# A change to a kernel

A Trainium2 kernel in raw Bass. Each change is traced through the code before it is run; then its result is given, and at the end why.

## The inputs

The reference program's inputs, by name, type and shape:

~~~text
x: float32 [1250, 768]
src: int32 [41250]
dst: int32 [41250]
L0_gnn_Wsrc: float32 [2, 768, 768]
L0_gnn_bsrc: float32 [2, 768]
L0_gnn_Wdst: float32 [2, 768, 768]
L0_gnn_bdst: float32 [2, 768]
L0_gnn_attn: float32 [2, 8, 96]
L0_gnn_ln_w: float32 [2, 768]
L0_gnn_ln_b: float32 [2, 768]
L0_gnn_on_w: float32 [768]
L0_gnn_on_b: float32 [768]
L0_mix_W_qkv: float32 [768, 2304]
L0_mix_b_qkv: float32 [2304]
L0_mix_W_out: float32 [768, 768]
L0_mix_b_out: float32 [768]
L0_ffn_in_weight: float32 [384, 768]
L0_ffn_in_bias: float32 [384]
L0_ffn_out_weight: float32 [384, 768]
~~~

## The kernel

This version passes the check below. Parts that the changes do not touch are left out, as marked.

~~~python
from contextlib import ExitStack, contextmanager
import concourse.bass as bass
from concourse import mybir
F32, BF16, I32 = mybir.dt.float32, mybir.dt.bfloat16, mybir.dt.int32
ALU, ACT, AX = mybir.AluOpType, mybir.ActivationFunctionType, mybir.AxisListType
P = 128
N, D, E = 1250, 768, 41250
LAYERS, H = 2, 8
HD = D // H
NT = -(-N // P)
FULL = N // P
LAST = N - FULL * P
KC = D // P
HALF = D // 2
# ... lines 15 to 25 left out
S = 32
# ... lines 27 to 37 left out
BANK = 512
# ... lines 39 to 57 left out
def allocator(nc, ctx):
    def sb(name, shape, dtype=F32):
        return ctx.enter_context(nc.sbuf_tensor(name, shape, dtype))
# ... lines 61 to 80 left out
class Norm:
# ... lines 82 to 94 left out
    def vector(self, dve, data, gain=None, offset=None):
        with dve.Fori(0, NT) as t:
            for half in range(2):
                dve.bn_stats(rows_of(self.stats, t * 2 + half),
                             rows_of(data[:, :, half * HALF:(half + 1) * HALF], t)).then_inc(self.stats_done, 1)
# ... lines 100 to 246 left out
def persistent(nc, sb):
    def dram(name, shape, dtype=F32):
        return nc.dram_tensor(name, shape, dtype).ap()
    return dict(
        nc=nc,
        ident=sb("ident", [P, P]),
# ... lines 253 to 281 left out
BANKS = 4
# ... lines 283 to 311 left out
def attend(layer, ahead, sums, table, local_rows, run_flags, src_index, dst_local, first_dst, still_first, block_of, sum_of,
           iota_row, split_of, ident, head_rows, quarter_mask, dst_rows, sems, nc, **_):
    with ExitStack() as ctx:
        def sb(name, shape, dtype=F32):
            return ctx.enter_context(nc.sbuf_tensor(f"{name}_{layer}", shape, dtype))
        def psum(name):
            return ctx.enter_context(nc.psum_tensor(f"{name}_{layer}", [P, BANK], F32))
# ... lines 319 to 335 left out
        turned = [psum(f"at_turned{c}") for c in range(BANKS)]
# ... lines 337 to 349 left out
        with nc.Block() as block:
# ... lines 351 to 393 left out
            def _(act):
                def bend(m, b, c, first=False):
# ... lines 396 to 398 left out
                    act.activation(relu[c][:], turned[chunk(b, c)][:], ACT.Relu, scale=attn_size[:, c:c + 1]).then_inc(bent, 1)
# ... lines 400 to 441 left out
            def _(pe):
                def turn_chunk(m, b, round, at, c):
# ... lines 444 to 447 left out
                    for j in range(G):
                        into = turned[chunk(b, c)][:, j * P:(j + 1) * P]
                        pe.matmul(into, dst_rows[:, bass.ds(at[j], 1), c * P:(c + 1) * P].rearrange("p o d -> p (o d)"),
                                  place[b][:, j * P:(j + 1) * P], start=True, stop=False)
                        last = pe.matmul(into, rows[b][:, j, c * P:(c + 1) * P], ident[:],
                                         is_transpose=True, start=False, stop=True)
                    last.then_inc(turned_done, 1)
                def turn_linear(m):
                    pe.wait_ge(linear_ready, m + 1)
                    pe.wait_ge(scanned, m * SCANS + (SCANS - 1))
                    pe.matmul(heads[:, 0:P], linear[:].rearrange("p j r -> p (j r)"), ident[:], is_transpose=True, start=True, stop=False)
# ... lines 459 to 468 left out
                def turn_back(m):
                    pe.wait_ge(weights_ready, m * EXPS + EXPS)
                    pe.wait_ge(scanned, m * SCANS + (SCANS + 3))
                    pe.transpose(back[:, 0:P], shifted[:], ident[:]).then_inc(turned_back, 1)
# ... lines 473 to 641 left out
assert CUT <= BANK
def load_and_mix(keep, x, src, dst, W_qkv, b_qkv, nodes_t, kv, wq, q_bias, wq_loaded, q_bias_loaded, nc, nodes, ident, iota_p, node_of, iota_row,
                 row_valid, head_mask, head_rows, quarter_mask, src_pad, dst_pad, unsorted, **_):
    with ExitStack() as ctx:
# ... lines 646 to 653 left out
        here, after, falls = sb("mx_here", [EP, ER]), sb("mx_after", [EP, ER]), sb("mx_falls", [EP, ER])
        count, ones = sb("mx_count", [EP, 1]), sb("mx_ones", [EP, P])
        shift = sb("mx_shift", [P, NT])
        turned = ctx.enter_context(nc.psum_tensor("mx_turned", [P, 2 * BANK], F32))
        key_ps = ctx.enter_context(nc.psum_tensor("mx_key_ps", [P, 2, BANK], F32))
        value_ps = ctx.enter_context(nc.psum_tensor("mx_value_ps", [P, 2, BANK], F32))
        kv_ps = ctx.enter_context(nc.psum_tensor("mx_kv_ps", [P, 2, BANK], F32))
        falls_ps = kv_ps[:, 0, BANK - 1:BANK]
# ... lines 662 to 670 left out
        with nc.Block() as block:
            @block.sync
            def _(sp):
# ... lines 674 to 676 left out
                def load_w(s):
                    for half in range(2):
                        at = (s + 1) * D + half * HALF
                        sp.dma_start(w[s][:, :, half * HALF:(half + 1) * HALF],
                                     W_qkv[:, at:at + HALF].rearrange("(c p) n -> p c n", p=P)).then_inc(w_loaded[s][half], 16)
# ... lines 682 to 694 left out
            def _(pool):
                pool.memset(ident[:], 0.0).then_inc(made, 1)
                pool.memset(row_valid[:], 1.0).then_inc(made, 1)
                pool.wait_ge(made, 2)
                pool.affine_select(out=ident[:], in_=ident[:], compare_op=ALU.not_equal, fill=1.0, base=0,
# ... lines 700 to 712 left out
            def _(act):
# ... lines 714 to 719 left out
                def copy_turned(t):
                    act.wait_ge(turned_done, t + 1)
                    act.activation(nodes_t[:, :, t * P:(t + 1) * P], turned[:, 0:D].rearrange("p (c n) -> p c n", c=KC), ACT.Copy).then_inc(turned_copied, 1)
# ... lines 723 to 745 left out
            def _(pe):
                def turn(t):
# ... lines 748 to 750 left out
                    for c in range(KC):
                        last = pe.transpose(turned[:, c * P:(c + 1) * P], nodes[:, t, c * P:(c + 1) * P], ident[:])
                    last.then_inc(turned_done, 1)
                def product(t, s, ps, taken, done):
                    if t:
                        pe.wait_ge(taken, t)
                    for half in range(2):
                        if t == 0:
                            pe.wait_ge(w_loaded[s][half], 16)
                        for c in range(KC):
                            last = pe.matmul(ps[:, half, 0:HALF], nodes_t[:, c, t * P:(t + 1) * P], w[s][:, c, half * HALF:(half + 1) * HALF],
# ... lines 762 to 789 left out
            def _(dve):
# ... lines 791 to 798 left out
                def measure(g):
                    first, n = PARTS[g]
                    dve.wait_ge(x_loaded[g], 16 if first + n <= FULL else 32)
                    for t in range(n):
                        for half in range(2):
                            dve.bn_stats(norms[g].stats[:, 2 * t + half, :], nodes[:, first + t, half * HALF:(half + 1) * HALF]).then_inc(stats_done, 1)
# ... lines 805 to 809 left out
                def make_masks():
                    dve.wait_ge(made, 4)
                    dve.tensor_reduce(head_mask[:], by_head(ident[:]), AX.XY, ALU.add).then_inc(masked, 1)
                    quarters = ident[:].rearrange("p (j a m) -> p j a m", j=QS, m=HM)[:, :, 0:HH, :]
# ... lines 814 to 824 left out
                def tile(t):
                    b = t % 2
                    dve.wait_ge(key_done, t + 1)
                    step(dve.tensor_tensor(key[:].rearrange("p (s d) -> p s d", s=2), key_ps[:, :, 0:HALF],
# ... lines 829 to 833 left out
                    for half in range(2):
                        at = D + half * HALF
                        step(dve.tensor_tensor(value[b][:, half * 3:half * 3 + 3, 0:P],
                                               value_ps[:, half, 0:HALF].rearrange("p (a d) -> p a d", a=3),
                                               kv_bias[:, at:at + HALF].rearrange("p (a d) -> p a d", a=3), ALU.add))
# ... lines 839 to 871 left out
def mix_queries_out_and_index(keep, ahead, Wsrc, W_qkv, nodes_t, kv, wq, q_bias, wq_loaded, q_bias_loaded, out_loads, x, dst, w_out, out_bias, offset, out_loaded, mixed_t, x_mix, nc, ident, iota_p, node_of, split_of, iota_row, src_index,
                      dst_local, first_dst, still_first, block_of, sum_of, src_pad, dst_pad, local_rows, global_rows, run_flags, block_list, **_):
    with ExitStack() as ctx:
        sb = allocator(nc, ctx)
        room = sb("mx_room", [P, 6 * BANK])
        total = [room[:, b * D:(b + 1) * D] for b in range(ROWS)]
        low, high, query = ([room[:, (2 * k + b) * BANK:(2 * k + b + 1) * BANK] for b in range(2)] for k in range(3))
        pair_kv, pair_sum = sb("mx_pair_kv", [P, PAIRS, P]), sb("mx_pair_sum", [P, PAIRS, P])
        den, minus_bias = sb("mx_den", [P, BANK]), sb("mx_minus_bias", [P, PAIRS])
        before = sb("ix_before", [1, 1])
# ... lines 882 to 901 left out
        banks = ctx.enter_context(nc.psum_tensor("mx_banks", [P, 8, BANK], F32))
# ... lines 903 to 915 left out
        with nc.Block() as block:
# ... lines 917 to 977 left out
            def _(pe):
                def tile(t, between=None):
# ... lines 980 to 982 left out
                    for half in range(2):
                        if half and between:
                            between()
                        for c in range(KC):
                            last = pe.matmul(out_ps[t % 2][:, half, 0:HALF], mixed_t[:, c, t * P:(t + 1) * P], w_out[:, c, half * HALF:(half + 1) * HALF],
# ... lines 988 to 1017 left out
                def turn_lists():
                    pe.wait_ge(cols_ready, 2)
                    for c in range(COLS):
                        for k, what in enumerate((rows[:, c, 0, :], local[:, c, :])):
                            pe.transpose(ps[:, 1 + k, c * P:(c + 1) * P], what, ident[:]).then_inc(summed, 1)
# ... lines 1023 to 1035 left out
            def _(dve):
# ... lines 1037 to 1049 left out
                def add_tile(t):
# ... lines 1051 to 1055 left out
                    dve.tensor_tensor(halves, out_ps[t % 2][:, :, 0:HALF], halves, ALU.add).then_inc(summed_up, 1)
# ... lines 1057 to 1248 left out
        pool, low = step.engine, kind * self.width
        high = low + self.parts[part][1]
        var, spread, rstd = self.var[:, low:high], self.spread[:, part + kind, low:high], self.rstd[:, part + kind, low:high]
        step(pool.tensor_scalar(var, spread, 1.0 / D, LN_EPS, ALU.mult, ALU.add))
        step(pool.tensor_tensor(rstd, var, self.exponent[:, low:high], ALU.pow))
        pool.sem_inc(self.rooted, 1)
class Settle:
    def __init__(self, nc, sb, psum, name, layer, sums, nodes, ident, ln_w, ln_b, norms, spare_ps=None, spared=0):
        self.spare_ps, self.spared = spare_ps, spared
        self.norms, self.parts = norms, norms.parts
        self.layer, self.sums, self.nodes, self.ident, self.ln_w, self.ln_b = layer, sums, nodes, ident, ln_w, ln_b
        self.gain, self.offset = sb(name + "_gain", [P, D]), sb(name + "_offset", [P, D])
        self.mean = [sb(f"{name}_mean{b}", [P, D]) for b in range(2)]
        self.bent = [sb(f"{name}_bent{b}", [P, D]) for b in range(2)]
        self.junk = sb(name + "_junk", [P, D])
        self.inverse = sb(name + "_inverse", [P, H])
        self.moved_ps = psum
        (self.loaded, self.moved, self.order, self.averaged, self.below, self.exp_done, self.lifted, self.settled, self.centred, self.squared,
         self.shrunk, self.finished) = (nc.alloc_semaphore(f"{name}_{s}") for s in (
             "loaded", "moved", "order", "averaged", "below", "exp_done", "lifted", "settled", "centred", "squared", "shrunk", "finished"))
    def target(self, t):
        return self.spare_ps if self.spare_ps is not None and t < self.spared and t % 2 else self.moved_ps
    def load(self, sp):
        sp.dma_start(self.gain[:], self.ln_w[self.layer:self.layer + 1, :].broadcast_to([P, D])).then_inc(self.loaded, 16)
        sp.dma_start(self.offset[:], self.ln_b[self.layer:self.layer + 1, :].broadcast_to([P, D])).then_inc(self.loaded, 16)
    def move(self, pe, t):
        if t >= (2 if self.spare_ps is not None and t < self.spared else 1):
            pe.wait_ge(self.averaged, t - 1 if self.spare_ps is not None and t < self.spared else t)
        for k in range(HH):
            for m in range(HM):
                for q in range(QS):
                    last = pe.matmul(self.target(t)[q * S:(q + 1) * S, k, m * HW:(m + 1) * HW], self.ident[:, m * S:(m + 1) * S],
                                     self.sums[:, q * NT + t, k * HW:(k + 1) * HW], start=True, stop=True)
        last.then_inc(self.moved, 1)
    def heads(self, ap):
        return ap.rearrange("p (k m d) -> p k m d", k=HH, m=HM)
    def take(self, step, t):
        dve = step.engine
        dve.wait_ge(self.moved, t + 1)
        if t:
            dve.wait_ge(self.averaged, t)
        inverse = self.inverse[:].rearrange("p (k m) -> p k m", k=HH)
        step(dve.tensor_scalar(inverse, self.target(t)[:, :, HD:HM * HW:HW], TINY, None, ALU.max))
        step(dve.reciprocal(inverse, inverse))
        if t > 1:
            dve.wait_ge(self.below, t - 1)
            dve.wait_ge(self.lifted, t - 1)
        dve.tensor_tensor(self.heads(self.mean[t % 2][:]), self.target(t)[:, :, 0:HM * HW].rearrange("p k (m d) -> p k m d", m=HM)[:, :, :, 0:HD],
                          inverse.unsqueeze(3).broadcast_to([P, HH, HM, HD]), ALU.mult).then_inc(self.averaged, 1)
    def bend(self, act, t):
        act.wait_ge(self.averaged, t + 1)
        if t > 1:
            act.wait_ge(self.settled, t - 1)
        act.activation(self.bent[t % 2][:], self.mean[t % 2][:], ACT.Relu, scale=-1.0).then_inc(self.below, 1)
        act.wait_ge(self.below, t + 1)
        act.activation(self.bent[t % 2][:], self.bent[t % 2][:], ACT.Exp, scale=-1.0).then_inc(self.exp_done, 1)
    def lift(self, dve, t):
        dve.wait_ge(self.averaged, t + 1)
        dve.scalar_tensor_tensor(self.nodes[:, t, :], self.mean[t % 2][:], 0.0, self.nodes[:, t, :], ALU.max, ALU.add).then_inc(self.lifted, 1)
    def add(self, dve, t):
        dve.wait_ge(self.exp_done, t + 1)
        dve.wait_ge(self.lifted, t + 1)
        dve.scalar_tensor_tensor(self.nodes[:, t, :], self.bent[t % 2][:], -1.0, self.nodes[:, t, :], ALU.add, ALU.add,
                                 accum_out=self.norms.total_of(t)).then_inc(self.settled, 1)
        dve.wait_ge(self.settled, t + 1)
        dve.tensor_scalar(self.norms.centre_of(t), self.norms.total_of(t), -1.0 / D, None, ALU.mult).then_inc(self.centred, 1)
    def square(self, act, t):
        act.wait_ge(self.centred, t + 1)
        if t:
            act.wait_ge(self.squared, t)
        act.activation(self.junk[:], self.nodes[:, t, :], ACT.Square, bias=self.norms.centre_of(t), accum_out=self.norms.spread_of(t)).then_inc(self.squared, 1)
    def shrink(self, dve, t):
        dve.wait_ge(self.squared, t + 1)
        dve.scalar_tensor_tensor(self.nodes[:, t, :], self.nodes[:, t, :], self.norms.centre_of(t), self.gain[:], ALU.add, ALU.mult).then_inc(self.shrunk, 1)
    def close(self, dve, t, total=None):
        dve.wait_ge(self.shrunk, t + 1)
        self.norms.ready(dve, t)
        dve.scalar_tensor_tensor(self.nodes[:, t, :], self.nodes[:, t, :], self.norms.rstd_of(t), self.offset[:], ALU.mult, ALU.add,
                                 accum_out=total).then_inc(self.finished, 1)
TURN_PARTS = ((0, 1), (1, 2), (3, 2), (5, 2), (7, 2), (9, 1))
# ... lines 1329 to 1334 stand in the diff
    return ap.rearrange("p (g x) -> p g x", x=H * QUAD)[:, :, half * H * QUAD // 2:(half + 1) * H * QUAD // 2]
def turnover(layer, ahead, Wsrc, bsrc, Wdst, bdst, attn, ln_w, ln_b, sums, dst_rows, worn, index_ready, place_ready, local_loaded, gathered, nc, ident, split_of, local_rows, nodes, table, head_mask,
             src_index, run_flags, global_rows, **_):
    with ExitStack() as ctx:
        sb = allocator(nc, ctx)
        name = f"pr{layer}"
        room = sums[:].rearrange("p s d -> p (s d)")[:, 0:KC * D]
        w_src, bias = ahead.w_src, [sb(f"{name}_b{s}", [P, D]) for s in range(2)]
        if layer:
            w_dst = room.rearrange("p (c n) -> p c n", c=KC)
            node_t = [sb(f"{name}_node_t{b}", [P, KC, P])[:] for b in range(2)]
        else:
            w_dst = sb(name + "_w_dst", [P, KC, D])[:]
            node_t = [turned_nodes(sums)[:, :, t * P:(t + 1) * P] for t in range(NT)]
        attn_lin, prod = sb(name + "_attn_lin", [P, D]), sb(name + "_prod", [P, D])
        src_row = [ahead.room[:, KC * D + b * TX:KC * D + (b + 1) * TX] for b in range(2)]
        parts = [sb(f"{name}_parts{b}", [P, SPLIT, D], BF16) for b in range(2)]
        turned = ctx.enter_context(nc.psum_tensor(name + "_turned", [P, 2 * BANK], F32))
        ps = [ctx.enter_context(nc.psum_tensor(f"{name}_ps{b}", [P, 2, BANK], F32)) for b in range(2)]
        moved_ps = ctx.enter_context(nc.psum_tensor(name + "_moved_ps", [P, 2, BANK], F32))
        (dst_w_loaded, attn_loaded, attn_ready, bias_loaded, turned_done, node_t_ready, product_done, product_taken, row_ready, order,
         split_ready, split_done, ones_made) = (nc.alloc_semaphore(f"{name}_{s}") for s in (
             "dst_w_loaded", "attn_loaded", "attn_ready", "bias_loaded", "turned_done", "node_t_ready", "product_done",
             "product_taken", "row_ready", "order", "split_ready", "split_done", "ones_made"))
        row_stored, parts_moved = ([nc.alloc_semaphore(f"{name}_{s}{b}") for b in range(2)] for s in ("row_stored", "parts_moved"))
        settle = Settle(nc, sb, moved_ps, f"se{layer}", layer - 1, sums, nodes, ident, ln_w, ln_b, RowNorms(nc, sb, name + "_norms", TURN_PARTS, 1), ps[1], 3) if layer else None
        dst_row = settle.junk if layer else sb(name + "_dst_row", [P, D])
        attn_rows_loaded, attn_turned, ends_loaded, fresh, rest_cleared, sums_cleared = (nc.alloc_semaphore(f"{name}_{s}") for s in (
            "attn_rows_loaded", "attn_turned", "ends_loaded", "fresh", "rest_cleared", "sums_cleared"))
        MOVES = QS * 16
        held = KC * D if layer else NT * D
        flat = sums[:].rearrange("p s d -> p (s d)")
        def buffer(i):
            return node_t[i % len(node_t)]
        with nc.Block() as block:
            @block.gpsimd
            def _(pool):
                for signal in worn:
                    pool.sem_clear(signal)
                pool.sem_inc(fresh, 1)
                step = Link(pool, settle.norms.order) if settle else None
                def scale(turn):
                    pool.wait_ge(settle.squared, sum(TURN_PARTS[turn]))
                    settle.norms.scales(step, turn)
                if settle:
                    step(pool.memset(settle.norms.exponent[:], -0.5))
                    scale(0)
                    scale(1)
                for c in range(KC):
                    pool.dma_start(ahead.attn_rows[c:c + 1, :], attn.rearrange("l h d -> (l h d)")[layer * D:(layer + 1) * D]
                                 .rearrange("(h c g r) -> c g h r", c=KC, g=HK // QUAD, r=QUAD)[c:c + 1]).then_inc(attn_rows_loaded, 16)
                for j in range(G):
                    quarter, first, last = slice(j * S, (j + 1) * S), 1 + j * NM * P, (j + 1) * NM * P
                    pool.dma_start(ahead.cont_b[quarter], run_flags[0:1, j, 0:1].broadcast_to([S, 1])).then_inc(ends_loaded, 16)
                    for k, at in enumerate((first, last)):
                        pool.dma_start(ahead.ends[quarter, k:k + 1], global_rows[at:at + 1].rearrange("(o e) -> o e", o=1).broadcast_to([S, 1])).then_inc(ends_loaded, 16)
                if settle:
                    for turn in range(2, TURNS - 1):
                        scale(turn)
                    pool.wait_ge(settle.moved, NT)
                    scale(TURNS - 1)
                pool.memset(flat[:, held:], 0.0).then_inc(rest_cleared, 1)
                for b in range(2):
                    pool.wait_ge(row_stored[b], 16 * NT // 2)
                pool.wait_ge(product_done, 2 * NT)
                pool.wait_ge(index_ready, UNROLL)
                for b in range(2):
                    for j in range(G):
                        pool.sem_inc(rest_cleared, 1)
                        pool.indirect_dma_start(ahead.rows[b][:, j, :], None, table,
                                                bass.IndirectOffsetOnAxis(ahead.index[b][:, j:j + 1], 0)).then_inc(gathered[b], 16)
                if settle:
                    pool.wait_ge(product_done, 4 * NT)
                    pool.memset(flat[:, 0:held], 0.0).then_inc(sums_cleared, 1)
                else:
                    for t in range(NT):
                        pool.wait_ge(product_done, 2 * (NT + t + 1))
                        pool.memset(node_t[t], 0.0).then_inc(sums_cleared, 1)
            @block.sync
            def _(sp):
# ... lines 1415 to 1426 left out
                if settle:
# ... lines 1428 to 1430 left out
                    load_w(w_dst, Wdst, dst_w_loaded)
                    for t in range(5, NT):
                        store(t)
                else:
                    load_w(w_dst, Wdst, dst_w_loaded)
# ... lines 1436 to 1449 left out
            def _(act):
                def copy_turned(i):
# ... lines 1452 to 1454 left out
                    act.activation(buffer(i), turned[:, 0:D].rearrange("p (c n) -> p c n", c=KC), ACT.Copy).then_inc(node_t_ready, 1)
# ... lines 1456 to 1466 left out
                    settle.bend(act, 0)
                    settle.square(act, 0)
                    settle.bend(act, 1)
                    for turn in range(TURNS):
                        first, second, third = (turned_in(turn + k) for k in range(3))
                        copy_turned(first[0])
                        if turn == 0:
                            scale_attn()
                        for t in second[1:2]:
                            settle.bend(act, t)
                        for t in first[1:2]:
                            copy_turned(t)
                        for t in second:
                            settle.square(act, t)
                        for t in third[0:1]:
                            settle.bend(act, t)
                    copy_turned(NT)
                else:
                    scale_attn()
                for t in range(NT):
                    if settle and t + 1 < NT:
                        copy_turned(NT + t + 1)
                    split(t)
                act.wait_ge(split_done, 2 * SPLIT * NT)
                for q in range(QS // 2, QS):
                    act.dma_start(dst_rows[:, NT - 1 + q * NT, :], parts[(NT - 1) % 2][q * S:(q + 1) * S, :, :]).then_inc(parts_moved[(NT - 1) % 2], 16)
            @block.tensor
            def _(pe):
                def turn_tile(i):
                    t = i % NT
                    if settle and i < NT:
                        pe.wait_ge(settle.finished, t + 1)
                    if i:
                        pe.wait_ge(node_t_ready, i)
                    for c in range(KC):
                        last = pe.transpose(turned[:, c * P:(c + 1) * P], nodes[:, t, c * P:(c + 1) * P], ident[:])
                    last.then_inc(turned_done, 1)
                def product(i, w, between=None):
                    if settle:
                        pe.wait_ge(node_t_ready, i + 1)
                    if i > 1:
                        pe.wait_ge(product_taken, i - 1)
                    if settle and i == 1:
                        pe.wait_ge(settle.averaged, settle.spared)
                    for half in range(2):
                        if half and between:
                            between()
                        for c in range(KC):
                            last = pe.matmul(ps[i % 2][:, half, 0:HALF], buffer(i)[:, c, :], w[:, c, half * HALF:(half + 1) * HALF],
                                             start=c == 0, stop=c == KC - 1)
                        last.then_inc(product_done, 1)
                def first_pass(turn):
                    coming = turned_in(turn)
                    turn_tile(coming[0])
                    if turn == 0:
                        settle.move(pe, MOVED_FIRST)
                        pe.wait_ge(ahead.w_loaded, 16 * (layer + 1))
                    for n, t in enumerate(coming):
                        def between():
                            if n == 0:
                                for u in coming[1:2]:
                                    turn_tile(u)
                                if turn + 1 == TURNS:
                                    turn_tile(NT)
                            if t + MOVED_FIRST + 1 < NT:
                                settle.move(pe, t + MOVED_FIRST + 1)
                        product(t, w_src, between)
                if settle:
                    for t in range(MOVED_FIRST):
                        settle.move(pe, t)
                    for turn in range(TURNS):
                        first_pass(turn)
                else:
                    pe.wait_ge(ahead.w_loaded, 16 * (layer + 1))
                    for t in range(NT):
                        product(t, w_src)
                pe.wait_ge(dst_w_loaded, 16)
                pe.wait_ge(attn_rows_loaded, 16 * KC)
                pe.transpose(moved_ps[:, 0, 0:KC], ahead.attn_rows[:], ident[0:KC, 0:KC]).then_inc(attn_turned, 1)
                for t in range(NT):
# ... lines 1547 to 1552 stand in the diff
                def add_bias(i, row, offset, ready=()):
                    for half in range(2):
                        heads = slice(half * H // 2, (half + 1) * H // 2)
                        dve.wait_ge(product_done, 2 * i + half + 1)
                        step(dve.tensor_tensor(by_head(row[:, 0:D])[:, heads], ps[i % 2][:, half, 0:HALF].rearrange("p (h g r) -> p h g r", h=H // 2, r=QUAD),
                                               offset[:, half * HALF:(half + 1) * HALF].rearrange("p (h g r) -> p h g r", h=H // 2, r=QUAD), ALU.add))
                        for signal in ready:
                            dve.sem_inc(signal, 1)
                    dve.sem_inc(product_taken, 1)
                def source(t):
                    row = src_row[t % 2]
                    if t > 1:
                        dve.wait_ge(row_stored[t % 2], 16 * (t // 2))
                    add_bias(t, row, bias[0])
                    step(dve.tensor_tensor(prod[:], row[:, 0:D], attn_lin[:], ALU.mult))
                    step(dve.tensor_reduce(row[:, D + 1::QUAD], by_head(prod[:]), AX.XY, ALU.add))
                    dve.sem_inc(row_ready, 1)
                def destination(t):
                    add_bias(NT + t, dst_row, bias[1], (split_ready,))
                    for s in range(SPLIT - 1):
                        for half in range(2):
                            dve.wait_ge(split_done, 2 * (SPLIT * t + s) + half + 1)
                            rest = heads_half(dst_row[:], half)
                            step(dve.tensor_tensor(rest, rest, heads_half(parts[t % 2][:, s, :], half), ALU.subtract))
                            dve.sem_inc(split_ready, 1)
                    dve.wait_ge(split_done, 2 * (SPLIT * t + SPLIT))
                def turn_attn():
                    size, sign, turned_attn = ahead.attn_size, ahead.attn_sign, moved_ps[:, 0, 0:KC]
                    dve.wait_ge(attn_turned, 1)
                    step(dve.tensor_scalar(size[:], turned_attn, -1.0, None, ALU.mult))
                    step(dve.tensor_tensor(size[:], turned_attn, size[:], ALU.max))
                    step(dve.tensor_scalar(sign[:], turned_attn, 0.0, None, ALU.is_ge))
                    step(dve.tensor_scalar(sign[:], sign[:], 2.0, -1.0, ALU.mult, ALU.add))
                    for from_, c in JOINED:
                        step(dve.tensor_tensor(ahead.pair_sign[:, c:c + 1], sign[:, from_:from_ + 1], sign[:, c:c + 1], ALU.mult))
                    for c in range(KC):
                        step(dve.tensor_scalar(ahead.sign_mask[:, c, :], head_mask[:], sign[:, c:c + 1], 1.0 - SLOPE, ALU.mult, ALU.mult))
                for b in range(2):
                    dve.memset(src_row[b][:, D:TX], 1.0).then_inc(ones_made, 1)
                dve.wait_ge(ones_made, 2)
                if settle:
                    def take(t):
                        settle.take(settling, t)
                        settle.lift(dve, t)
                    take(0)
                    take(1)
                    settle.add(dve, 0)
                    dve.wait_ge(settle.loaded, 32)
                    for turn in range(TURNS + 1):
                        behind, closing, coming, later = (turned_in(turn + k) for k in (-1, 0, 1, 2))
                        for t in closing:
                            settle.shrink(dve, t)
                            settle.close(dve, t)
                        for t in coming[1:2]:
                            take(t)
                        if turn == 1:
                            dve.wait_ge(bias_loaded, 32)
                            dve.wait_ge(attn_ready, 1)
                        for t in behind[0:1]:
                            source(t)
                        for t in coming:
                            settle.add(dve, t)
                        for t in behind[1:2]:
                            source(t)
                        for t in later[0:1]:
                            take(t)
                else:
                    dve.wait_ge(bias_loaded, 32)
                    dve.wait_ge(attn_ready, 1)
                    for t in range(NT):
                        source(t)
                destination(0)
                dve.wait_ge(fresh, 1)
                for b in range(UNROLL):
                    dve.tensor_copy(ahead.index[b][:], rows_of(src_index, b)).then_inc(index_ready, 1)
                destination(1)
                turn_attn()
                destination(2)
                for b in range(2):
                    dve.wait_ge(local_loaded[b], 16)
# ... lines 1633 to 1637 left out
def finish(on_w, in_weight, in_bias, out_weight, out, ln_w, ln_b, sums, nc, ident, nodes, x_mix, **_):
    with ExitStack() as ctx:
# ... lines 1640 to 1650 left out
        turned = ctx.enter_context(nc.psum_tensor("fi_turned", [P, 2 * BANK], F32))
        hidden_ps = [ctx.enter_context(nc.psum_tensor(f"fi_hidden_ps{b}", [P, BANK], F32)) for b in range(2)]
        out_ps = ctx.enter_context(nc.psum_tensor("fi_out_ps", [P, 2, BANK], F32))
        moved_ps = ctx.enter_context(nc.psum_tensor("fi_moved_ps", [P, 2, BANK], F32))
# ... lines 1655 to 1661 left out
        settle = Settle(nc, sb, moved_ps, "se", LAYERS - 1, sums, nodes, ident, ln_w, ln_b, norms, out_ps, AHEAD)
# ... lines 1663 to 1666 left out
        with nc.Block() as block:
# ... lines 1668 to 1699 left out
            def _(act):
# ... lines 1701 to 1715 left out
                def copy_turned(t):
# ... lines 1717 to 1719 left out
                    act.activation(node_t[t % 2][:], turned[:, 0:D].rearrange("p (c n) -> p c n", c=KC), ACT.Copy).then_inc(node_t_ready, 1)
# ... lines 1721 to 1726 left out
                def turn_weight(c):
                    act.wait_ge(w_turned, c + 1)
                    act.activation(w_in[:, :, c * P:(c + 1) * P], turned[:, 0:D].rearrange("p (c n) -> p c n", c=KC), ACT.Copy).then_inc(w_ready, 1)
# ... lines 1730 to 1763 left out
            def _(pe):
                def turn_node(t):
# ... lines 1766 to 1768 left out
                    for c in range(KC):
                        last = pe.transpose(turned[:, c * P:(c + 1) * P], nodes[:, t, c * P:(c + 1) * P], ident[:])
# ... lines 1771 to 1780 left out
                def put_out(t):
                    pe.wait_ge(hidden_ready, HC * (t + 1))
                    for half in range(2):
# ... lines 1784 to 1787 left out
                        for c in range(HC):
                            last = pe.matmul(out_ps[:, half, 0:HALF], hidden[t % 2][:, c, :], w_out[:, c, half * HALF:(half + 1) * HALF],
                                             start=c == 0, stop=c == HC - 1)
                        last.then_inc(out_done, 1)
                def turn_weights():
                    pe.wait_ge(w_in_loaded, 16)
                    for c in range(HC):
                        if c:
                            pe.wait_ge(w_ready, c)
                        for n in range(KC):
                            last = pe.transpose(turned[:, n * P:(n + 1) * P], w_in_rows[:, c, n * P:(n + 1) * P], ident[:])
# ... lines 1799 to 1823 left out
            def _(dve):
# ... lines 1825 to 1839 left out
                def add(t):
                    dve.wait_ge(node_ready, t + 1)
                    for half in range(2):
                        row = y[:, t, half * HALF:(half + 1) * HALF]
                        dve.wait_ge(out_done, 2 * t + half + 1)
                        dve.tensor_tensor(row, out_ps[:, half, 0:HALF], row, ALU.add).then_inc(added, 1)
# ... lines 1846 to 1887 left out
        sums = allocator(nc, ctx)("sums", [P, NS + G - 1, HH * HW])
# ... lines 1889 to 1920 left out
~~~

## The check

Each version is built for the chip and then run in the instruction-level simulator with its race detector on. The run must end, and the outputs must be finite and agree with the reference within bounds. A version can fail by a data race, a semaphore race, a deadlock, NaN or inf, wrong values, a read of memory that it has not written, or a refusal by the build. The simulator fills memory that was never written with NaN and refuses most reads of bytes that still belong to an earlier tile.

## Change 1, to the kernel above

~~~diff
--- before.py
+++ after.py
@@ -1329,6 +1329,7 @@
 TURNS = len(TURN_PARTS)
 MOVED_FIRST = sum(TURN_PARTS[1])
 assert sum(n for _, n in TURN_PARTS) == NT
+WARM = 36
 def turned_in(turn):
     return range(TURN_PARTS[turn][0], sum(TURN_PARTS[turn])) if 0 <= turn < TURNS else ()
 def heads_half(ap, half):
@@ -1547,6 +1548,8 @@
                     if settle and t + 1 < NT:
                         turn_tile(NT + t + 1)
                     product(NT + t, w_dst)
+                for n in range(WARM):
+                    pe.matmul(turned[:, n % 8 * P:(n % 8 + 1) * P], ident[:], ident[:], start=True, stop=True)
             @block.vector
             def _(dve):
                 step, settling = Link(dve, order), Link(dve, settle.order) if settle else None
~~~

### Trace

1. Hunk one adds the module constant `WARM = 36`. Hunk two adds, after the `for t in range(NT)` loop of `turnover`'s PE stream, 36 matmuls. Each reads `ident` twice and writes one 128-column piece of the PSUM tensor `turned`. No wait, increment, SBUF tensor or PSUM tensor is added. The code runs in both layers.

2. Bounds and shapes. `turned` is `[P, 2 * BANK]`, so 1024 fp32 columns. n=0 writes 0:128, n=3 writes 384:512, n=4 writes 512:640, n=7 writes 896:1024, n=8 returns to 0:128, and n=35 (35 % 8 = 3) writes 384:512. Every piece lies inside one 512-column bank. The stationary operand is `[128,128]`, the moving one `[128,128]`, the output `[128,128]`. `ident` comes from `sb("ident", [P, P])` with default F32. `Settle.move` already gives PE an fp32 slice of it as `lhsT`, and PE transposes take it whole as `rhs`. An SBUF read by both PE paths is legal, with fp32 output in PSUM.

3. Are the bytes of `ident` written? Pool's `memset` and `affine_select` in `load_and_mix` make it, and PE transposes there consume it before `turnover` runs. No printed line of `turnover` writes it; the two added reads meet only other reads.

4. Layer 1: can a warm matmul overwrite `turned` while ACT still copies it? The reader is `act.activation(buffer(i), turned[:, 0:D]...)` with `.then_inc(node_t_ready, 1)`. NT = 10. ACT copies i = 0..9 in the turns, 10 through `copy_turned(NT)`, and 11..19 through `copy_turned(NT + t + 1)` for t = 0..8: 20 copies.
   On PE, t=0 issues `turn_tile(11)`, then `product(10)`; t=4 issues `turn_tile(15)`, then `product(14)`; t=8 issues `turn_tile(19)`, then `product(18)`; t=9 turns nothing and issues `product(19)`.
   `product(19)` begins with `pe.wait_ge(node_t_ready, i + 1)`, a wait for 20. The sole printed increment is one per copy, so 20 means the last read of `turned` has completed. The warm matmuls follow that wait on the same queue. The overwrite question closes there.

5. Layer 0: `settle` is None, and `product` skips the `node_t_ready` wait. Does anything read `turned`? The printed `turn_tile` calls are inside `if settle` or `first_pass`, which runs only under `if settle`. The printed ACT calls of `copy_turned` are likewise in the settling branch or behind `settle and`. The tensor is idle, so a missing wait exposes no printed access, and the new values are never consumed.

6. Do the writes collide with another bank user? `turned` takes 2 banks, the two `ps` tensors 4, `moved_ps` 2: eight together. During the warm run DVE may still read `ps[1]` for tile 19, and `turn_attn` may read `moved_ps`. Both are separate live tensors of whole banks. ACT's `split` works on lines left out, but the destination row it serves is `dst_row` in SBUF. No printed access shares a bank with the warm writes.

7. Write after write: n=8 rewrites n=0's columns, with no semaphore. The Trainium skill's TensorE page states that matmuls start and complete in program order, so these land in issue order; all are full-array matmuls, so no different row tiles meet in a bank. The same order covers the earlier transposes in layer 1.

8. Does `start=True` clear somebody's accumulation? By the skill's PSUM page, it clears bits over the output's bank and written quadrants. The accumulation of `product(19)` lives in `ps[1]`, elsewhere. `turned` holds no open group, and each warm matmul is a complete group.

9. Semaphores and the end of the block: the last product still increments `product_done` itself, reaching 40, so Pool's and DVE's waits keep their sources. The warm matmuls wait for nothing and cannot stall. They carry no increment, so could they still run when `attend` reuses the banks? PE's own later writes follow in program order, and a printed ACT read of its `turned` waits on chunks fed by those later PE matmuls. How `nc.Block()` closes, and other first accesses to PSUM in `attend`, are not printed; that leaves a small residual.

10. Space: no tensor grows. The local `n` of the new loop is outside `first_pass`, whose `n` is its own.

11. Weighing: the riskiest new access is the layer 1 overwrite of `turned`, closed by `pe.wait_ge(node_t_ready, i + 1)` at i = 19. Layer 0 has no reader. The forecast is that the version passes, with unchanged outputs and only extra PE work; the residual is the unprinted block end.

Verdict before the run: it passes the check (chance of passing: 94 in 100).

### Result

The version passed the check. It also gave the right result on a Trainium2 chip.

## Why change 1 passed

A near version failed with a data race:

~~~text
RaceCondition: Single-core race (core 0)
WRITE(sums) without proper synchronization with prior op READ(sums) which is PE instruction #888, but this WRITE is only synchronized with PE instructions through #878.
Prior Instruction I-3391 :  PE Matmult out=[dt.float32@pr0_turned_set+512:[[1024, 128], [1, 384]]] in=[dt.float32@pr0_w_dst_set:[[4608, 128], [1, 384]], dt.float32@sums_set+1152:[[8342, 128], [1, 128]]] start_tensor_calc=True stop_tensor_calc=True tile_size=(128, 128) tile_position=(0, 0) 
Current Instruction I-2900 :  PL Memset wait:S[pr0_product_done]>=40 out=[dt.float32@sums_set+1152:[[8342, 128], [1280, 6], [1, 128]]] mode=Const constant=0  update:S[pr0_sums_cleared]++1
~~~

From that version to this one:

~~~diff
--- before.py
+++ after.py
@@ -1330,5 +1330,5 @@
 MOVED_FIRST = sum(TURN_PARTS[1])
 assert sum(n for _, n in TURN_PARTS) == NT
-WARM = 12
+WARM = 36
 def turned_in(turn):
     return range(TURN_PARTS[turn][0], sum(TURN_PARTS[turn])) if 0 <= turn < TURNS else ()
@@ -1550,5 +1550,5 @@
                     product(NT + t, w_dst)
                 for n in range(WARM):
-                    pe.matmul(turned[:, n % 2 * BANK:n % 2 * BANK + HALF], buffer(2 * NT - 1)[:, 0, :], w_dst[:, 0, 0:HALF], start=True, stop=True)
+                    pe.matmul(turned[:, n % 8 * P:(n % 8 + 1) * P], ident[:], ident[:], start=True, stop=True)
             @block.vector
             def _(dve):
~~~

The easiest place to break is what the added matmuls read. They come after the last `last.then_inc(product_done, 1)` and carry no increment. So Pool's last memset, which waits `2 * (NT + t + 1)` = 40 at t = 9 in layer 0, is ordered after the products but not after them. The code gives that rule.

The near version read `buffer(2 * NT - 1)[:, 0, :]`, which is `node_t[9]`, a view of `sums` starting at column 9 * 128 = 1152. Its message names this pair: a PE read of `sums_set+1152`, and the Pool memset with `S[pr0_product_done]>=40` on the same bytes, synchronised only through PE instruction #878 while the read is #888.

This version reads `ident[:]` for both operands. `ident` is a separate tensor, written in the printed code by Pool in `load_and_mix`, so the memset has nothing to collide with. In layer 1 the near version would also have read `w_dst` and `node_t[1]`; there `w_dst` lies in `sums` and is cleared at `4 * NT` = 40 (not run as a reported pair).

The writes go to `turned`. In layer 1 the last ACT copy is awaited by `pe.wait_ge(node_t_ready, i + 1)` at i = 19; in layer 0 no printed line uses `turned` otherwise.

The trace in hindsight. The forecast was right. Step 3 decided it, since the added reads of `ident` "meet only other reads"; step 4 closes the PSUM overwrite correctly. The trace never tested the reads against Pool's memset of `sums` at 40, and step 11 ranks the overwrite of `turned` highest.

Step 6 is false in "`turn_attn` may read `moved_ps`" during the warm run. `product(19)` waits for `product_taken` 18, so `destination(7)` has taken tile 17, and `turn_attn` stands before `destination(2)` on DVE. Its conclusion about separate banks holds.

Step 9 left the end of `nc.Block()` and the unseen PSUM accesses of `attend` open; the pass shows no reported race there, and the chip run gave the right result.

To carry over. When filler matmuls are added after the last increment that releases a buffer, check every operand they read against the writers waiting on that increment, as well as the PSUM they write.
